# A change to a kernel

A Trainium2 kernel in raw Bass. Each change is traced through the code before it is run; then its result is given, and at the end why.

## The inputs

From the reference program:

~~~python
kernel_name = 'mk_perceiver_d1_seqx_r8_75bda9'
~~~

The reference program's inputs, by name, type and shape:

~~~text
x: float32 [16, 64, 128]
ctx_1024: float32 [16, 1601, 128]
L0_xattn_ln1_g: float32 [128]
L0_xattn_ln1_b: float32 [128]
L0_xattn_ln2_g: float32 [128]
L0_xattn_ln2_b: float32 [128]
L0_xattn_Wq: float32 [128, 1024]
L0_xattn_Wkv: float32 [128, 2048]
L0_xattn_Wo: float32 [1024, 128]
L0_attn_Wq: float32 [256, 128]
L0_attn_Wk: float32 [256, 128]
L0_attn_Wv: float32 [256, 128]
L0_attn_Wo: float32 [128, 256]
L0_attn_lq1: float32 [16, 8]
L0_attn_lk1: float32 [16, 8]
L0_attn_lq2: float32 [16, 8]
L0_attn_lk2: float32 [16, 8]
L0_attn_rms_scale: float32 [16]
L0_ffn_gate_w: float32 [8, 128]
L0_ffn_gate_b: float32 [8]
L0_ffn_expert_w: float32 [8, 128, 128]
L0_ffn_expert_b: float32 [8, 128]
~~~

## The kernel

This version passes the check below. Parts that the changes do not touch are left out, as marked.

~~~python
import concourse.bass as bass
from concourse import mybir
from contextlib import ExitStack
F32 = mybir.dt.float32
F16 = mybir.dt.float16
ALU = mybir.AluOpType
ACT = mybir.ActivationFunctionType
AX = mybir.AxisListType
B, NQ, D = 16, 64, 128
NCTX = 1601
H, DH = 16, 64
COLS = H * NQ
FULL = NCTX // 128
REST = NCTX - FULL * 128
TILES = FULL + 1
UNITS = TILES + 1
LAT = TILES
# ... lines 18 to 23 stand in the diff
SH, SD = 16, 8
NE = 8
class Turn:
    def __init__(self, off, i=None, step=2):
        self.off, self.i, self.step = off, i, step
    def plus(self, d):
        return Turn(self.off + d, self.i, self.step)
    def times(self, per, add=0):
        if self.i is None:
            return per * self.off + add
        return self.i * (self.step * per) + (per * self.off + add)
class Signal:
    def __init__(self, sem, per=1):
        self.sem, self.per = sem, per
# ... lines 38 to 43 stand in the diff
        ([], [("q", 2)]),
        ([("q", 3)], [("t", 0)]),
        ([("t", 1), ("sr", 0)], [("t", 2)]),
# ... lines 47 to 56 left out
BANK = bank_of_items()
assert BANK[("ol", 0)] != BANK[("ol", 1)]
STATS_AT = {0: range(0, 3), 1: range(3, 6), 2: range(6, 11), 3: range(11, 13)}
NORMALISE_AT = {6: range(0, 2), 7: range(2, 4), 8: range(4, 6), 9: range(6, 8), 10: range(8, 10), 11: range(10, 12),
                12: range(12, 13)}
PREP = ("q", "t", "m", "mt")
def rows_of(u):
    return 128 if u < FULL else (REST if u == FULL else NQ)
def perceiver(nc, x, ctx_in, ln1_g, ln1_b, ln2_g, ln2_b, Wq, Wkv, Wo, aWq, aWk, aWv, aWo,
              lq1, lk1, lq2, lk2, rms_scale, gate_w, gate_b, expert_w, expert_b, out):
    es = ExitStack()
    with es:
        def sb(name, shape, dt=F32):
            return es.enter_context(nc.sbuf_tensor(name, shape, dt))
        def sem(name, per=1):
            return Signal(es.enter_context(nc.semaphore(name)), per)
        ident = sb("ident", [128, 128])
# ... lines 74 to 86 stand in the diff
        q_hi = [part(2048 * p, 1024, F16) for p in range(2)]
        q_lo = [part(2048 * p + 1024, 1024, F16) for p in range(2)]
        p_hi = [part(4096 + 1024 * k, 512, F16) for k in range(NPB)]
        p_lo = [part(4608 + 1024 * k, 512, F16) for k in range(NPB)]
        o_sb = part(8192, 2048).rearrange("p (k n) -> p k n", k=2)
# ... lines 92 to 95 left out
        At = part(6144, 1024).rearrange("p (h m) -> p h m", m=64)
        AT = part(7168, 1024).rearrange("p (h n) -> p h n", n=128)
        prod = [part(8192 + 1024 * p, 1024).rearrange("p (e o) -> p e o", o=D) for p in range(2)]
# ... lines 99 to 115 stand in the diff
        ck_lo = [sb(f"ck_lo{p}", [NQ, D], F16) for p in range(2)]
        raw = [sb(f"raw{p}", [128, TILES, D]) for p in range(2)]
        xk_hi = [sb(f"xk_hi{p}", [128, TILES, D], F16) for p in range(2)]
# ... lines 119 to 121 left out
        srow = sb("srow", [1, COLS])
        attnT = sb("attnT", [128, B * NQ])
        st = sb("st", [128, 16, 6])
        sm = sb("sm", [128, 8, 16])
# ... lines 126 to 145 left out
        nlam = sb("nlam", [128, SH])
        mask = sb("mask", [128, NQ])
        gw_sb = sb("gw_sb", [NE, 128])
# ... lines 149 to 154 stand in the diff
        W = [es.enter_context(nc.psum_tensor(f"W{k}", [128, 512], F32)) for k in range(2)]
        ld_w = sem("ld_w")
        ld_gb = sem("ld_gb")
        ld_x = sem("ld_x")
# ... lines 159 to 164 stand in the diff
        dve_link = sem("dve_link")
        folded = sem("folded")
# ... lines 167 to 172 stand in the diff
        rstd_rdy = sem("rstd_rdy")
        rstd_ctx = sem("rstd_ctx")
        lat_rdy = sem("lat_rdy")
        lat_t = sem("lat_t")
# ... lines 177 to 182 stand in the diff
        pv_done = sem("pv_done", UNITS)
        oa_free = sem("oa_free")
        pe_item = {k: sem("pe_" + k, n) for k, n in
                   (("q", 4), ("t", 4), ("m", MAXIMA), ("mt", 2), ("sr", 1), ("bc", 2), ("pj", 1))}
        q_hi_done = sem("q_hi_done", 4)
        free = {"q": sem("q_lo_done", 4), "t": sem("t_copied", 4), "m": sem("m_reduced", MAXIMA),
# ... lines 189 to 199 stand in the diff
        srow_done = sem("srow_done")
        dve_step = sem("dve_step", 4)
        def pbuf(turn, u):
# ... lines 203 to 205 left out
        def load_raw(sp, turn):
            p = turn.off % 2
            b = turn.times(1)
            first = ctx_in[bass.ds(b, 1), 0:FULL * 128, :] if turn.i is not None else ctx_in[b:b + 1, 0:FULL * 128, :]
            last = ctx_in[bass.ds(b, 1), FULL * 128:NCTX, :] if turn.i is not None else ctx_in[b:b + 1, FULL * 128:NCTX, :]
            sp.dma_start(raw[p][:, 0:FULL, :],
# ... lines 212 to 225 stand in the diff
        def bn(turn, t):
            r = rows_of(t)
# ... lines 228 to 262 left out
        LAST = Turn(B - 1)
        def carry(pool, turn, site):
            if turn.i is not None:
                nc.gpsimd.tensor_tensor(carrier[:, site:site + 1], carrier[:, 14:15], carrier[:, 15:16], ALU.mult)
# ... lines 267 to 312 left out
        def small_weights_scalar(act):
            act.wait_ge(lam_in.sem, 1)
            nc.scalar.activation(lexp[:], lsum[:], ACT.Exp).then_inc(lam_exp.sem, 1)
            for g in range(5):
# ... lines 317 to 320 left out
                if g == 3:
                    act.wait_ge(rms_rdy.sem, 1)
                    nc.scalar.copy(wvaT[:], w[:, 0:256])
                    ins = nc.scalar.activation(woaT[:].rearrange("p c n -> p (c n)"), w[:, 256:512], ACT.Copy,
                                               scale=rmsc[:])
# ... lines 326 to 342 left out
        def bc(ap, n):
# ... lines 344 to 346 left out
            def link(ins):
                chain[0] += 1
                ins.then_inc(tail_dve.sem, 1)
                dve.wait_ge(tail_dve.sem, chain[0])
# ... lines 351 to 457 left out
        def tail_gpsimd(pool):
            def columns(t):
# ... lines 460 to 462 left out
                src = tile_cols(hT, t).rearrange("p (j n) -> p j n", j=2)
# ... lines 464 to 551 left out
        def tail_tensor(pe):
            mm = nc.tensor.matmul
            pe.wait_ge(free["pj"].sem, free["pj"].upto(LAST))
# ... lines 555 to 569 left out
                    pe.wait_ge(free["bc"].sem, free["bc"].upto(LAST, 1))
# ... lines 571 to 662 left out
            def expert_bias(t):
                if t >= 2:
# ... lines 665 to 670 stand in the diff
            for t in range(TB):
                ins = nc.tensor.transpose(OA[0:NE, t // 4, 128 * (t % 4):128 * (t % 4) + 128], lg[:, 8, t, :], ident[:])
# ... lines 673 to 681 left out
        def _(sp):
            with nc.allow_non_contiguous_dma(reason="columns of gains and biases"):
                for k, v in enumerate((ln1_g, ln1_b, ln2_g, ln2_b)):
                    sp.dma_start(gb[:, k:k + 1], v.rearrange("(p o) -> p o", o=1)).then_inc(ld_gb.sem, 16)
                for k, v in enumerate((ln1_g, ln2_g)):
                    sp.dma_start(g0row[0:1, k, :], v[0:1].rearrange("(o n) -> o n", o=1)).then_inc(ld_gb.sem, 16)
            sp.dma_start(lx[:], x.rearrange("b q d -> q b d")).then_inc(ld_x.sem, 16)
            sp.dma_start(wq_sb[:], Wq).then_inc(ld_w.sem, 16)
            sp.dma_start(wkv_sb[:], Wkv).then_inc(ld_w.sem, 16)
            sp.dma_start(wo_sb[:], Wo.rearrange("(n p) d -> p n d", p=128)).then_inc(ld_w.sem, 16)
            load_raw(sp, Turn(0))
            load_raw(sp, Turn(1))
            sp.dma_start(xres[:], x.rearrange("(t j) q d -> (j q) t d", j=2)).then_inc(ld_res.sem, 16)
            sp.wait_ge(padded.sem, 1)
            for j in range(4):
                for kind, wt, r0, r1 in ((0, aWq, 0, 16), (1, aWk, 0, 8), (2, aWk, 8, 16)):
                    src = wt.rearrange("(c j k) d -> j k c d", c=4, j=4)[j, r0:r1]
                    sp.dma_start(wpad[32 * j + r0:32 * j + r1, kind, :, :], src).then_inc(ld_a.sem, 16)
            sp.dma_start(wv_sb[:], aWv.rearrange("(c p) d -> p c d", p=128)).then_inc(ld_a.sem, 16)
            sp.dma_start(woa_sb[:], aWo).then_inc(ld_a.sem, 16)
            for k, v in enumerate((lq1, lk1, lq2, lk2)):
                sp.dma_start(lv[:, k, :], v.rearrange("h (o d) -> o (h d)", o=1).to_broadcast([128, 128]))\
                  .then_inc(ld_a.sem, 16)
            with nc.allow_non_contiguous_dma(reason="one scale per row"):
                for h in range(8):
                    sp.dma_start(rmsc[16 * h:16 * h + 16, :], rms_scale.rearrange("(p o) -> p o", o=1))\
# ... lines 708 to 720 stand in the diff
            sp.wait_ge(ex_out.sem, 16 * TB)
        @block.vector
        def _(dve):
            chain = [0]
            def link(ins):
                chain[0] += 1
                ins.then_inc(dve_link.sem, 1)
# ... lines 728 to 750 stand in the diff
                ins = nc.vector.tensor_scalar(fold[:, k, :], ident[:], gb[:, 2 * k:2 * k + 1], None, ALU.mult)
            link(ins)
            for k in range(2):
                ins = nc.vector.tensor_scalar(fold[0:1, k, :], ones[0:1, :], g0row[0:1, k, :], -1.0, ALU.mult, ALU.mult)
            link(ins)
# ... lines 756 to 785 stand in the diff
            dve.wait_ge(lat_cp.sem, 1)
            nc.vector.tensor_tensor(lT_lo[:], lT[:], lT_hi[:], ALU.subtract).then_inc(lat_lo.sem, 1)
            small_weights_vector(dve, link)
            def statistics(turn, u):
                if u == 0:
                    dve.wait_ge(ld_raw[turn.off % 2].sem, raw_loaded(turn))
                    if not (turn.i is None and turn.off == 0):
                        dve.wait_ge(normed.sem, normed.upto(turn.plus(-1)))
                for t in STATS_AT.get(u, ()):
                    ins = bn(turn, t)
                if u == 3:
                    k = [0]
                    def step(ins):
                        ins.then_inc(dve_step.sem, 1)
# ... lines 800 to 806 stand in the diff
                cols = slice(c * HALF, (c + 1) * HALF)
# ... lines 808 to 823 stand in the diff
                    if not (turn.i is None and turn.off < 2):
                        dve.wait_ge(pv_done.sem, pv_done.upto(turn.plus(-2), TILES - 1))
# ... lines 826 to 832 stand in the diff
                nc.vector.tensor_reduce(mx[:, r, c:c + 1], W[BANK[("m", n)]][:, 0:width], AX.X, ALU.max)\
                  .then_inc(free["m"].sem, 1)
                if n == MAXIMA - 1:
                    dve.wait_ge(free["m"].sem, free["m"].upto(turn, n))
                    if not (turn.i is None and turn.off == 0):
                        dve.wait_ge(pe_item["mt"].sem, pe_item["mt"].upto(turn.plus(-1), 1))
                    nc.vector.tensor_reduce(m16[:], mx[:], AX.X, ALU.max, negate=True).then_inc(m16_done.sem, 1)
            def low_part(turn, u):
                r, k = rows_of(u), pbuf(turn, u)
                dve.wait_ge(e_done.sem, e_done.upto(turn, u))
                src = S[0:r, 2 * (u % 2):2 * (u % 2) + 2, :].rearrange("p a n -> p (a n)")
                nc.vector.tensor_tensor(p_lo[k][0:r, :], src, p_hi[k][0:r, :], ALU.subtract)\
                  .then_inc(lo_done.sem, 1)
            def denominators(turn):
                dve.wait_ge(oa_free.sem, oa_free.upto(turn))
                dve.wait_ge(free["ol"].sem, free["ol"].upto(turn, 1))
                nc.vector.tensor_tensor(srow[:], o_sb[0:1, 0, :], o_sb[0:1, 1, :], ALU.add).then_inc(srow_done.sem, 1)
# ... lines 850 to 857 left out
            def scale_outputs(turn, k):
                dve.wait_ge(pe_item["bc"].sem, pe_item["bc"].upto(turn, k))
                cols = slice(k * HALF, (k + 1) * HALF)
                w = W[BANK[("bc", k)]][:]
                nc.vector.tensor_tensor(o_sb[:, 0, cols], w, o_sb[:, 0, cols], ALU.mult)
                nc.vector.tensor_tensor(o_sb[:, 1, cols], w, o_sb[:, 1, cols], ALU.mult)\
                  .then_inc(free["bc"].sem, 1)
            def slot(b, prep=True, post=True, stats=True):
                nxt, old = b.plus(1), b.plus(-1)
                for u in range(UNITS):
                    if stats:
                        statistics(b.plus(2), u)
                    for kind, k in PLAN[u][0] + PLAN[u][1]:
                        if kind == "q" and prep:
                            queries_low(nxt, k)
                        if kind == "m" and prep:
                            maxima(nxt, k)
                        if kind == "sr" and post:
                            reciprocals(old)
                        if kind == "bc" and post:
                            scale_outputs(old, k)
                    low_part(b, u)
# ... lines 880 to 893 stand in the diff
            for early, late in PLAN:
                for kind, k in early + late:
# ... lines 896 to 912 left out
        def _(pool):
# ... lines 914 to 924 left out
            for j in range(2):
                pool.wait_ge(consts.sem, 2 + j)
                nc.gpsimd.affine_select(out=mask[64 * j:64 * j + 64, :], in_=mask[64 * j:64 * j + 64, :],
                                        compare_op=ALU.is_ge, fill=-3e38, base=0,
                                        pattern=[[-1, NQ]], channel_multiplier=1).then_inc(consts.sem, 1)
# ... lines 930 to 935 left out
            for rnd in range(2):
                inverse_deviation(pool, rnd)
# ... lines 938 to 943 stand in the diff
                    lo, hi, f = token_group(xk_lo, turn, g), token_group(xk_hi, turn, g), token_group(raw, turn, g)
                    pool.wait_ge(split_hi.sem, split_hi.upto(turn, g))
                    nc.gpsimd.tensor_tensor(lo, f, hi, ALU.subtract).then_inc(split.sem, 1)
            def at64(t, turn):
                if turn.i is None:
                    return t[:, 64 * turn.off:64 * turn.off + 64]
                return t[:, bass.ds(turn.times(64), 64)]
# ... lines 951 to 954 left out
            def current_T(turn):
                p = turn.off % 2
                if not (turn.i is None and turn.off < 2):
                    pool.wait_ge(s_done.sem, s_done.upto(turn.plus(-2), LAT))
                carry(pool, turn, 6 + turn.off % 2)
                nc.gpsimd.tensor_copy(cT_hi[p][:], at64(lT_hi, turn))
                nc.gpsimd.tensor_copy(cT_lo[p][:], at64(lT_lo, turn)).then_inc(curT.sem, 1)
            def current_k(turn):
                p = turn.off % 2
                if not (turn.i is None and turn.off < 2):
                    pool.wait_ge(pv_done.sem, pv_done.upto(turn.plus(-2), LAT))
# ... lines 966 to 1009 stand in the diff
                nc.scalar.copy(q_hi[p][:, c * HALF:(c + 1) * HALF], W[BANK[("q", c)]][:]).then_inc(q_hi_done.sem, 1)
            def transposed(turn, g):
                act.wait_ge(pe_item["t"].sem, pe_item["t"].upto(turn, g))
                p, w = turn.off % 2, (512 if g < 3 else REST)
                src = W[BANK[("t", g)]][:].bitcast(F16)
                nc.scalar.copy(xT_hi[p][:, 512 * g:512 * g + w], src[:, 0:w])
                nc.scalar.copy(xT_lo[p][:, 512 * g:512 * g + w], src[:, 512:512 + w]).then_inc(free["t"].sem, 1)
            def shift_row(turn, k):
                act.wait_ge(pe_item["mt"].sem, pe_item["mt"].upto(turn, k))
                nc.scalar.copy(q_hi[turn.off % 2][0:1, k * HALF:(k + 1) * HALF], W[BANK[("mt", k)]][0:1, :])\
                  .then_inc(free["mt"].sem, 1)
            def exponentials(turn, u):
# ... lines 1022 to 1025 left out
                src = S[0:r, 2 * (u % 2):2 * (u % 2) + 2, :].rearrange("p a n -> p (a n)")
                nc.scalar.activation(p_hi[k][0:r, :], src, ACT.Exp, scale=sigma[0:r, 0:1])
                nc.scalar.activation(src, src, ACT.Exp, scale=sigma[0:r, 0:1]).then_inc(e_done.sem, 1)
            def outputs(turn):
                act.wait_ge(pv_done.sem, pv_done.upto(turn, TILES - 1))
                nc.scalar.copy(o_sb[:, 0, :], OA[:].rearrange("p a n -> p (a n)")).then_inc(oa_free.sem, 1)
            def latent_outputs(turn):
                act.wait_ge(pv_done.sem, pv_done.upto(turn, LAT))
                for k in range(2):
                    nc.scalar.copy(o_sb[:, 1, k * HALF:(k + 1) * HALF], W[BANK[("ol", k)]][:])\
                      .then_inc(free["ol"].sem, 1)
            def projected(turn):
# ... lines 1038 to 1044 stand in the diff
                    queries_high(nxt, k)
                if kind == "t" and prep:
# ... lines 1047 to 1055 stand in the diff
                    last = u == UNITS - 1
                    if last:
                        for item in early:
                            side_item(item, nxt, old, prep, post)
                    exponentials(b, u)
                    if u == 0 and post:
                        outputs(old)
                    if u == LATENTS_AT and post:
# ... lines 1064 to 1069 stand in the diff
            slot(Turn(0), post=False)
            with act.Fori(0, B // 2 - 2) as i:
# ... lines 1072 to 1081 stand in the diff
        def _(pe):
# ... lines 1083 to 1112 stand in the diff
            def bank_free(item, turn):
                bank = BANK[item]
                if bank in last_user:
                    (kind, k), t = last_user[bank]
                    pe.wait_ge(free[kind].sem, free[kind].upto(t, k))
                last_user[bank] = (item, turn)
            def side_item(item, turn):
                kind, k = item
                w, p = W[BANK[item]], turn.off % 2
# ... lines 1122 to 1131 stand in the diff
                    for t in (range(4 * k, 4 * k + 4) if k < 3 else [FULL]):
                        r = rows_of(t)
                        for x_, o in ((xk_hi, 0), (xk_lo, 512)):
# ... lines 1135 to 1151 stand in the diff
                if kind == "mt":
                    pe.wait_ge(m16_done.sem, m16_done.upto(turn))
                    for j in range(4):
                        ins = mm(w[0:1, 128 * j:128 * j + 128], m16[:, 4 * k + j:4 * k + j + 1], ident16[:],
                                 start=True, stop=True)
# ... lines 1157 to 1172 stand in the diff
                if not (turn.i is None and turn.off == 0 and u < 2):
                    pe.wait_ge(lo_done.sem, lo_done.upto(turn, u - 2))
                if u == 0:
                    pe.wait_ge(free["mt"].sem, free["mt"].upto(turn, 1))
                    pe.wait_ge(free["q"].sem, free["q"].upto(turn, 3))
# ... lines 1178 to 1181 left out
                cols = [slice(qc + HALF * k, qc + HALF * k + HALF) for k in range(2)]
# ... lines 1183 to 1193 left out
            def weigh(turn, u):
# ... lines 1195 to 1198 left out
                if u < LAT:
                    hi, lo, first, last = xk_hi[p][0:r, u, :], xk_lo[p][0:r, u, :], u == 0, u == TILES - 1
                    dst = [OA[:, k, :] for k in range(2)]
                else:
                    pe.wait_ge(curk.sem, curk.upto(turn))
                    hi, lo, first, last = ck_hi[p][:], ck_lo[p][:], True, True
                    for k in range(2):
                        bank_free(("ol", k), turn)
                    dst = [W[BANK[("ol", k)]][:] for k in range(2)]
                ph, pl = p_hi[kb], p_lo[kb]
                cols = [slice(HALF * k, HALF * k + HALF) for k in range(2)]
# ... lines 1210 to 1216 left out
            def slot(b, prep=True, post=True):
                nxt, old = b.plus(1), b.plus(-1)
                last_user.clear()
                for k in range(2):
                    last_user[BANK[("mt", k)]] = (("mt", k), b)
                def side_items(items):
                    for item in items:
                        if item[0] in PREP and prep:
                            side_item(item, nxt)
                        if item[0] not in PREP and post:
                            side_item(item, old)
                for u in range(UNITS):
                    scores(b, u)
                    side_items(PLAN[u][0])
                    if u >= 2:
                        weigh(b, u - 2)
                    elif post and u == 0:
                        weigh(old, TILES - 1)
                    elif post and u == LATENTS_AT:
                        weigh(old, LAT)
                    side_items(PLAN[u][1])
# ... lines 1238 to 1268 left out
        args.append(nc.dram_tensor(name, a.shape, mybir.dt.from_np(a.dtype), kind="ExternalInput").ap())
# ... lines 1270 to 1272 left out
~~~

## The check

Each version is built for the chip and then run in the instruction-level simulator with its race detector on. The run must end, and the outputs must be finite and agree with the reference within bounds. A version can fail by a data race, a semaphore race, a deadlock, NaN or inf, wrong values, a read of memory that it has not written, or a refusal by the build. The simulator fills memory that was never written with NaN and refuses most reads of bytes that still belong to an earlier tile. The race detector takes semaphore waits and drains, with what follows from them, as order. Queue order serves between TensorE's matmuls and transposes, except in the row-tile case below; on another engine it does not order a compute instruction's write after an earlier compute instruction's read, whatever the distance. It also counts as data races, when nothing orders them, two engines on one PSUM bank and 32-partition quadrant, reads included; two matmuls from different row tiles of one tiling mode into one bank and quadrant; and two Pool instructions in which different Q7 cores both read or both write the same 16 partitions, the cores being counted from each operand's start partition. A wait on an engine's compute instruction covers its earlier compute instructions. Most reads of SBUF or PSUM bytes last written under another tensor's name are refused, padding included.

## Change 1, to the kernel above

~~~diff
--- before.py
+++ after.py
@@ -18,6 +18,8 @@
 HALF = COLS // 2
 GROUPS = 4
 EPS = 1e-5
+OSCALE = 1024.0
+WMAX = 32768.0
 QMAX = 64.0
 NPB = 4
 TB = 8
@@ -38,6 +40,12 @@
     def upto(self, turn, k=0):
         return turn.times(self.per, k + 1)
 MAXIMA = 32
+LONG = [(r, c) for c in range(3) for r in range(8)]
+SHORT = [(r, 3) for r in range(8)]
+M_ORDER = LONG[0:3] + SHORT[0:1]
+for _k in range(7):
+    M_ORDER += LONG[3 * _k + 3:3 * _k + 5] + SHORT[_k + 1:_k + 2] + LONG[3 * _k + 5:3 * _k + 6]
+assert sorted(M_ORDER) == sorted(LONG + SHORT)
 def two(k):
     return [("m", 2 * k), ("m", 2 * k + 1)]
 PLAN = [([("q", 0), ("q", 1)], []),
@@ -74,13 +82,15 @@
         ident16 = sb("ident16", [128, 128], F16)
         ones = sb("ones", [128, 128])
         ones16 = sb("ones16", [1, 64], F16)
+        oscale = sb("oscale", [1, 1])
         region = sb("region", [128, 10 * 1024])
         def part(start, size, dt=F32):
             v = region[:, start:start + size]
             return v if dt == F32 else v.bitcast(dt)
         wq_sb = part(0, 1024)
         wkv_sb = part(1024, 2048)
-        wo_sb = part(3072, 1024).rearrange("p (n d) -> p n d", d=128)
+        wo_sb = part(9216, 1024).rearrange("p (n d) -> p n d", d=128)
+        G = part(0, 4096).rearrange("p (h c) -> p h c", h=H)
         wqT = part(4096, 1024).rearrange("p (n d) -> p n d", d=128)
         wkT = part(5120, 2048).rearrange("p (n d) -> p n d", d=256)
         wvT = part(7168, 2048).rearrange("p (n d) -> p n d", d=256)
@@ -99,17 +109,19 @@
         gb = sb("gb", [128, 4])
         g0row = sb("g0row", [1, 2, 1])
         fold = sb("fold", [128, 2, 128])
-        G = sb("G", [128, H, 256])
-        WO = sb("WO", [128, H, 256])
-        amax = sb("amax", [128, 2])
+        G_hi = sb("G_hi", [128, H, 256], F16)
+        G_lo = sb("G_lo", [128, H, 256], F16)
+        WO_hi = sb("WO_hi", [128, H, 256], F16)
+        WO_lo = sb("WO_lo", [128, H, 256], F16)
+        amax = sb("amax", [128, 6])
         sigma = sb("sigma", [128, 2])
+        wscale = sb("wscale", [128, 2])
         lx = sb("lx", [NQ, B, D])
         lk_hi = sb("lk_hi", [NQ, B, D], F16)
         lk_lo = sb("lk_lo", [NQ, B, D], F16)
         lT = sb("lT", [128, B * NQ])
         lT_hi = sb("lT_hi", [128, B * NQ], F16)
         lT_lo = sb("lT_lo", [128, B * NQ], F16)
-        cT = sb("cT", [128, NQ])
         cT_hi = [sb(f"cT_hi{p}", [128, NQ], F16) for p in range(2)]
         cT_lo = [sb(f"cT_lo{p}", [128, NQ], F16) for p in range(2)]
         ck_hi = [sb(f"ck_hi{p}", [NQ, D], F16) for p in range(2)]
@@ -149,6 +161,8 @@
         gwT = sb("gwT", [128, NE])
         gbias = sb("gbias", [128, NE])
         ew = sb("ew", [128, NE, 128])
+        o_hi = lT[:].bitcast(F16).rearrange("p (c n) -> p c n", c=2)
+        o_lo = ew[:].rearrange("p e o -> p (e o)").bitcast(F16).rearrange("p (c n) -> p c n", c=2)
         eb = sb("eb", [NE, 128])
         S = es.enter_context(nc.psum_tensor("S", [128, 4, 512], F32))
         OA = es.enter_context(nc.psum_tensor("OA", [128, 2, 512], F32))
@@ -159,6 +173,7 @@
         ld_res = sem("ld_res")
         ld_raw = [sem(f"ld_raw{p}") for p in range(2)]
         ld_a = sem("ld_a")
+        ld_ew = sem("ld_ew")
         consts = sem("consts")
         padded = sem("padded")
         pool_link = sem("pool_link")
@@ -167,6 +182,10 @@
         pe_w = sem("pe_w")
         ev_w = sem("ev_w")
         amax_rdy = sem("amax_rdy")
+        wscale_rdy = sem("wscale_rdy")
+        wo_lo_done = sem("wo_lo_done")
+        g_hi_rdy = sem("g_hi_rdy")
+        sigma_rdy = sem("sigma_rdy")
         amax_all = sem("amax_all")
         g_rdy = sem("g_rdy")
         var_rdy = sem("var_rdy")
@@ -177,6 +196,7 @@
         lat_cp = sem("lat_cp")
         lat_hi = sem("lat_hi")
         lat_lo = sem("lat_lo")
+        rstd_step = sem("rstd_step")
         s_done = sem("s_done", UNITS)
         e_done = sem("e_done", UNITS)
         lo_done = sem("lo_done", UNITS)
@@ -189,11 +209,12 @@
                 "mt": sem("m_row", 2), "ol": sem("ol_copied", 2), "sr": sem("recip_done"),
                 "bc": sem("o_scaled", 2), "pj": sem("pj_copied", 1)}
         diag_done = sem("diag_done", 2)
+        o_hi_done = sem("o_hi_done", 2)
+        o_split = sem("o_split", 2)
         stats_ok = sem("stats_ok")
         normed = sem("normed")
         split_hi = sem("split_hi", GROUPS)
         split = sem("split", GROUPS)
-        cur32 = sem("cur32")
         curT = sem("curT")
         curk = sem("curk")
         m16_done = sem("m16_done")
@@ -212,14 +233,18 @@
                          first.rearrange("o (p t) d -> p (o t) d", t=FULL)).then_inc(ld_raw[p].sem, 16)
             sp.dma_start(raw[p][0:REST, FULL, :],
                          last.rearrange("o p d -> p (o d)")).then_inc(ld_raw[p].sem, 16)
-        LD_A = 16 * (12 + 2 + 4 + 8 + 4)
-        def stats_combine(P, n, link):
+        FOLDS = 3 * H // 2
+        fold_banks = [W[0][:, 0:256], W[1][:, 0:256], OA[:, 0, 0:256], OA[:, 1, 0:256]]
+        def fold_bank(n):
+            return fold_banks[n % 4]
+        LD_A = 16 * (12 + 2 + 4 + 8 + 3)
+        def stats_combine(P, n, link, half=0.5):
             mean_e, var_e, mean_o, var_o = (st[0:P, 0:n, k] for k in (1, 2, 4, 5))
             c = lambda k: sm[0:P, k, 0:n]
             nc.vector.tensor_tensor(c(2), mean_e, mean_o, ALU.subtract)
             nc.vector.tensor_tensor(c(3), var_e, var_o, ALU.add)
             link(nc.vector.tensor_tensor(c(4), mean_e, mean_o, ALU.add))
-            nc.vector.tensor_scalar(c(0), c(4), 0.5, None, ALU.mult)
+            nc.vector.tensor_scalar(c(0), c(4), half, None, ALU.mult)
             link(nc.vector.tensor_tensor(c(5), c(2), c(2), ALU.mult))
             link(nc.vector.scalar_tensor_tensor(c(6), c(5), 32.0, c(3), ALU.mult, ALU.add))
             return nc.vector.tensor_scalar(c(7), c(6), 1.0 / D, EPS, ALU.mult, ALU.add)
@@ -665,6 +690,7 @@
                     pe.wait_ge(ex_b.sem, t - 1)
                 mm(W[t % 2][:, 0:128], gT[:, 128 * t:128 * t + 128], eb[:], start=True, stop=True)\
                     .then_inc(ex_mm.sem, 1)
+            pe.wait_ge(ld_ew.sem, 16)
             experts(0)
             experts(1)
             wait(pe, "gates", Turn(0))
@@ -708,13 +734,14 @@
                       .then_inc(ld_a.sem, 16)
             sp.dma_start(gw_sb[:], gate_w).then_inc(ld_a.sem, 16)
             sp.dma_start(gbias[:], gate_b.rearrange("(o e) -> o e", o=1).to_broadcast([128, NE])).then_inc(ld_a.sem, 16)
-            sp.dma_start(ew[:], expert_w.rearrange("e d o -> d e o")).then_inc(ld_a.sem, 16)
             sp.dma_start(eb[:], expert_b).then_inc(ld_a.sem, 16)
             with sp.Fori(0, B // 2 - 1) as i:
                 for off in (2, 3):
                     n = Turn(off, i)
                     sp.wait_ge(split.sem, split.upto(n.plus(-2), GROUPS - 1))
                     load_raw(sp, n)
+            sp.wait_ge(free["pj"].sem, free["pj"].upto(LAST))
+            sp.dma_start(ew[:], expert_w.rearrange("e d o -> d e o")).then_inc(ld_ew.sem, 16)
             for t in range(TB):
                 sp.wait_ge(ex_add.sem, t + 1)
                 sp.dma_start(out[2 * t:2 * t + 2].rearrange("j q d -> (j q) d"), xb[:, t, :]).then_inc(ex_out.sem, 16)
@@ -728,23 +755,9 @@
                 dve.wait_ge(dve_link.sem, chain[0])
             nc.vector.memset(st[:], 0.0)
             nc.vector.memset(ones[:], 1.0)
+            nc.vector.memset(oscale[:], 1.0 / OSCALE)
             link(nc.vector.memset(ones16[:], 1.0))
             dve.wait_ge(consts.sem, 1)
-            dve.wait_ge(ld_x.sem, 16)
-            for rnd in range(2):
-                for b in range(B):
-                    ins = nc.vector.bn_stats(st[0:NQ, b, :], lx[:, b, :])
-                link(ins)
-                stats_combine(NQ, B, link).then_inc(var_rdy.sem, 1)
-                dve.wait_ge(rstd_rdy.sem, rnd + 1)
-                for b in range(B):
-                    ins = nc.vector.tensor_scalar(lx[:, b, :], lx[:, b, :], sm[0:NQ, 0, b:b + 1],
-                                                  sm[0:NQ, 1, b:b + 1], ALU.subtract, ALU.mult)
-                link(ins)
-            link(nc.vector.memset(lx[:, :, 0:1], 1.0))
-            nc.vector.tensor_copy(lk_hi[:], lx[:]).then_inc(lat_rdy.sem, 1)
-            dve.wait_ge(lat_rdy.sem, 1)
-            nc.vector.tensor_tensor(lk_lo[:], lx[:], lk_hi[:], ALU.subtract).then_inc(lat_lo.sem, 1)
             dve.wait_ge(ld_gb.sem, 96)
             dve.wait_ge(consts.sem, 2)
             for k in range(2):
@@ -756,30 +769,53 @@
             for k in range(2):
                 ins = nc.vector.tensor_copy(fold[:, k, 0:1], gb[:, 2 * k + 1:2 * k + 2])
             ins.then_inc(folded.sem, 1)
-            for n in range(24):
-                dve.wait_ge(pe_w.sem, n + 1)
-                hp, kind = n // 3, n % 3
-                dst = (wqT[:, hp, :], wkT[:, hp, :], wvT[:, hp, :])[kind]
-                src = W[n % 2][:, 128:256] if kind == 0 else W[n % 2][:, 0:256]
-                nc.vector.tensor_copy(dst, src).then_inc(ev_w.sem, 1)
-            for n in range(24, 24 + 2 * H):
-                dve.wait_ge(pe_w.sem, n + 1)
-                h, kind = (n - 24) // 2, n % 2
-                if kind == 0:
-                    ins = nc.vector.tensor_scalar(G[:, h, :], W[n % 2][:, 0:256], DH ** -0.5, None, ALU.mult)
-                else:
-                    ins = nc.vector.tensor_copy(WO[:, h, :], W[n % 2][:, 0:256])
-                ins.then_inc(ev_w.sem, 1)
-            dve.wait_ge(ev_w.sem, 24 + 2 * H)
+            dve.wait_ge(ld_x.sem, 16)
+            for rnd in range(2):
+                for b in range(B):
+                    ins = nc.vector.bn_stats(st[0:NQ, b, :], lx[:, b, :])
+                link(ins)
+                stats_combine(NQ, B, link).then_inc(var_rdy.sem, 1)
+                if rnd == 1:
+                    dve.wait_ge(ev_w.sem, FOLDS)
+                    nc.vector.tensor_reduce(amax[:, 0:1], wvT[:].rearrange("p n c -> p (n c)"), AX.X, ALU.max,
+                                            apply_absolute_value=True)
+                    nc.vector.tensor_reduce(amax[:, 1:2], wo_sb[:].rearrange("p n c -> p (n c)"), AX.X, ALU.max,
+                                            apply_absolute_value=True).then_inc(amax_rdy.sem, 1)
+                dve.wait_ge(rstd_rdy.sem, rnd + 1)
+                for b in range(B):
+                    ins = nc.vector.tensor_scalar(lx[:, b, :], lx[:, b, :], sm[0:NQ, 0, b:b + 1],
+                                                  sm[0:NQ, 1, b:b + 1], ALU.subtract, ALU.mult)
+                link(ins)
+            nc.vector.memset(lx[:, :, 0:1], 1.0).then_inc(lat_rdy.sem, 1)
+            dve.wait_ge(amax_all.sem, 1)
+            link(nc.vector.tensor_tensor(wscale[:, 1:2], amax[:, 3:4], amax[:, 4:5], ALU.mult))
+            link(nc.vector.tensor_scalar(wscale[:, 1:2], wscale[:, 1:2], 1e-30, DH / WMAX, ALU.max, ALU.mult))
+            link(nc.vector.reciprocal(wscale[:, 0:1], wscale[:, 1:2]))
+            nc.vector.tensor_scalar(wscale[:, 1:2], wscale[:, 1:2], 1.0 / OSCALE, None, ALU.mult)\
+              .then_inc(wscale_rdy.sem, 1)
+            dve.wait_ge(ev_w.sem, FOLDS + H)
             link(nc.vector.tensor_tensor(G[:, :, 128:129], G[:, :, 128:129], G[:, :, 0:1], ALU.subtract))
             link(nc.vector.memset(G[:, :, 0:1], 0.0))
-            nc.vector.tensor_reduce(amax[:, 0:1], G[:].rearrange("p h c -> p (h c)"), AX.X, ALU.max,
+            nc.vector.tensor_reduce(amax[:, 2:3], G[:].rearrange("p h c -> p (h c)"), AX.X, ALU.max,
                                     apply_absolute_value=True).then_inc(amax_rdy.sem, 1)
-            dve.wait_ge(amax_all.sem, 1)
-            link(nc.vector.tensor_scalar(sigma[:, 0:1], amax[:, 1:2], 1e-30, 129.0 / QMAX, ALU.max, ALU.mult))
-            link(nc.vector.reciprocal(sigma[:, 1:2], sigma[:, 0:1]))
-            nc.vector.tensor_scalar(G[:].rearrange("p h c -> p (h c)"), G[:].rearrange("p h c -> p (h c)"),
-                                    sigma[:, 1:2], None, ALU.mult).then_inc(g_rdy.sem, 1)
+            dve.wait_ge(lat_rdy.sem, 1)
+            link(nc.vector.tensor_copy(lk_hi[:], lx[:]))
+            nc.vector.tensor_tensor(lk_lo[:], lx[:], lk_hi[:], ALU.subtract).then_inc(lat_lo.sem, 1)
+            dve.wait_ge(amax_all.sem, 2)
+            link(nc.vector.tensor_scalar(sigma[:, 0:1], amax[:, 5:6], 1e-30, 129.0 / QMAX, ALU.max, ALU.mult))
+            nc.vector.reciprocal(sigma[:, 1:2], sigma[:, 0:1]).then_inc(sigma_rdy.sem, 1)
+            dve.wait_ge(sigma_rdy.sem, 1)
+            for k in range(2):
+                dve.wait_ge(g_hi_rdy.sem, k + 1)
+                h = slice(8 * k, 8 * k + 8)
+                nc.vector.scalar_tensor_tensor(G_lo[:, h].rearrange("p h c -> p (h c)"),
+                                               G[:, h].rearrange("p h c -> p (h c)"), sigma[:, 1:2],
+                                               G_hi[:, h].rearrange("p h c -> p (h c)"), ALU.mult, ALU.subtract)\
+                  .then_inc(g_rdy.sem, 1)
+            for h in range(H):
+                dve.wait_ge(ev_w.sem, FOLDS + H + h + 1)
+                nc.vector.scalar_tensor_tensor(WO_lo[:, h, :], fold_bank(FOLDS + H + h), wscale[:, 0:1],
+                                               WO_hi[:, h, :], ALU.mult, ALU.subtract).then_inc(wo_lo_done.sem, 1)
             dve.wait_ge(lat_t.sem, 1)
             nc.vector.tensor_copy(lT[:], S[:, 0:2, :].rearrange("p a n -> p (a n)")).then_inc(lat_cp.sem, 1)
             dve.wait_ge(lat_hi.sem, 1)
@@ -800,7 +836,7 @@
                         dve.wait_ge(dve_step.sem, dve_step.upto(turn, k[0]))
                         k[0] += 1
                     step(ins)
-                    last = stats_combine(128, TILES, step)
+                    last = stats_combine(128, TILES, step, half=-0.5)
                     last.then_inc(stats_ok.sem, 1)
             def queries_low(turn, c):
                 dve.wait_ge(q_hi_done.sem, q_hi_done.upto(turn, c))
@@ -808,16 +844,6 @@
                 p = turn.off % 2
                 nc.vector.tensor_tensor(q_lo[p][:, cols], W[BANK[("q", c)]][:], q_hi[p][:, cols], ALU.subtract)\
                   .then_inc(free["q"].sem, 1)
-            def normalise(turn, tiles):
-                if tiles[0] == 0:
-                    dve.wait_ge(rstd_ctx.sem, rstd_ctx.upto(turn))
-                x_ = raw[turn.off % 2]
-                for t in tiles:
-                    r = rows_of(t)
-                    ins = nc.vector.tensor_scalar(x_[0:r, t, :], x_[0:r, t, :], sm[0:r, 0, t:t + 1],
-                                                  sm[0:r, 1, t:t + 1], ALU.subtract, ALU.mult)
-                if tiles[-1] == TILES - 1:
-                    ins.then_inc(normed.sem, 1)
             def split_high(turn, g):
                 if g == 0:
                     dve.wait_ge(normed.sem, normed.upto(turn))
@@ -826,7 +852,7 @@
                 nc.vector.tensor_copy(token_group(xk_hi, turn, g), token_group(raw, turn, g)).then_inc(split_hi.sem, 1)
             def maxima(turn, n):
                 dve.wait_ge(pe_item["m"].sem, pe_item["m"].upto(turn, n))
-                c, r = n // 8, n % 8
+                r, c = M_ORDER[n]
                 if n == 0 and not (turn.i is None and turn.off == 0):
                     dve.wait_ge(m16_done.sem, m16_done.upto(turn.plus(-1)))
                 width = 512 if c < 3 else REST + NQ
@@ -880,14 +906,11 @@
                     if prep and u < 2:
                         split_high(nxt, 2 * u)
                         split_high(nxt, 2 * u + 1)
-                    if stats and u in NORMALISE_AT:
-                        normalise(b.plus(2), NORMALISE_AT[u])
                     if u == 2 and post:
                         denominators(old)
             for n in range(2):
                 for u in range(4):
                     statistics(Turn(n), u)
-                normalise(Turn(n), range(TILES))
                 if n == 0:
                     for g in range(GROUPS):
                         split_high(Turn(0), g)
@@ -938,6 +961,9 @@
             def inverse_deviation_ctx(turn):
                 pool.wait_ge(stats_ok.sem, stats_ok.upto(turn))
                 nc.gpsimd.tensor_tensor(sm[:, 1, 0:TILES], sm[:, 7, 0:TILES], mhalf[:, 0:TILES], ALU.pow)\
+                  .then_inc(rstd_step.sem, 1)
+                pool.wait_ge(rstd_step.sem, rstd_step.upto(turn))
+                nc.gpsimd.tensor_tensor(sm[:, 2, 0:TILES], sm[:, 0, 0:TILES], sm[:, 1, 0:TILES], ALU.mult)\
                   .then_inc(rstd_ctx.sem, 1)
             def split_tokens(turn):
                 for g in range(GROUPS):
@@ -966,44 +992,79 @@
                 carry(pool, turn, 8 + turn.off % 2)
                 nc.gpsimd.tensor_copy(ck_hi[p][:], at_batch(lk_hi, turn))
                 nc.gpsimd.tensor_copy(ck_lo[p][:], at_batch(lk_lo, turn)).then_inc(curk.sem, 1)
-            def current_32(turn):
-                if not (turn.i is None and turn.off < 1):
-                    pool.wait_ge(pe_item["q"].sem, pe_item["q"].upto(turn.plus(-1), 3))
-                carry(pool, turn, 10 + turn.off % 2)
-                nc.gpsimd.tensor_copy(cT[:], at64(lT, turn)).then_inc(cur32.sem, 1)
-            def slot(b, prep=True, stats=True):
+            def outputs_low(turn):
+                for k in range(2):
+                    cols = slice(k * HALF, (k + 1) * HALF)
+                    pool.wait_ge(o_hi_done.sem, o_hi_done.upto(turn, k))
+                    nc.gpsimd.tensor_tensor(o_lo[:, :, cols], o_sb[:, :, cols], o_hi[:, :, cols], ALU.subtract)\
+                      .then_inc(o_split.sem, 1)
+            def slot(b, prep=True, post=True, stats=True):
                 if prep:
+                    current_T(b.plus(1))
                     split_tokens(b.plus(1))
-                    current_T(b.plus(1))
                     current_k(b.plus(1))
                 if stats:
-                    current_32(b.plus(2))
                     inverse_deviation_ctx(b.plus(2))
-            pool.wait_ge(amax_rdy.sem, 1)
-            nc.gpsimd.partition_all_reduce(amax[:, 1:2], amax[:, 0:1], 128, bass.bass_isa.ReduceOp.max)\
-              .then_inc(amax_all.sem, 1)
+                if post:
+                    outputs_low(b.plus(-1))
+            for k, (c0, c1) in enumerate(((0, 2), (2, 3))):
+                pool.wait_ge(amax_rdy.sem, k + 1)
+                nc.gpsimd.partition_all_reduce(amax[:, 3 + c0:3 + c1], amax[:, c0:c1], 128, bass.bass_isa.ReduceOp.max)\
+                  .then_inc(amax_all.sem, 1)
+            inverse_deviation_ctx(Turn(0))
             pool.wait_ge(lat_lo.sem, 2)
-            pool.wait_ge(lat_cp.sem, 1)
-            current_32(Turn(0))
             current_T(Turn(0))
             current_k(Turn(0))
-            inverse_deviation_ctx(Turn(0))
             split_tokens(Turn(0))
             inverse_deviation_ctx(Turn(1))
-            current_32(Turn(1))
-            slot(Turn(0))
+            slot(Turn(0), post=False)
             with pool.Fori(0, B // 2 - 2) as i:
                 slot(Turn(1, i))
                 slot(Turn(2, i))
             slot(Turn(B - 3))
             slot(Turn(B - 2), stats=False)
+            slot(Turn(B - 1), prep=False, stats=False)
+            outputs_low(LAST)
             tail_gpsimd(pool)
         @block.scalar
         def _(act):
+            for n in range(FOLDS + H):
+                act.wait_ge(pe_w.sem, n + 1)
+                if n < FOLDS:
+                    hp, kind = n // 3, n % 3
+                    dst = (wqT[:, hp, :], wkT[:, hp, :], wvT[:, hp, :])[kind]
+                    ins = nc.scalar.copy(dst, fold_bank(n)[:, 128:256] if kind == 0 else fold_bank(n))
+                else:
+                    ins = nc.scalar.activation(G[:, n - FOLDS, :], fold_bank(n), ACT.Copy, scale=DH ** -0.5)
+                ins.then_inc(ev_w.sem, 1)
             act.wait_ge(lat_cp.sem, 1)
             nc.scalar.copy(lT_hi[:], lT[:]).then_inc(lat_hi.sem, 1)
-            act.wait_ge(g_rdy.sem, 1)
+            act.wait_ge(sigma_rdy.sem, 1)
+            for k in range(2):
+                h = slice(8 * k, 8 * k + 8)
+                nc.scalar.activation(G_hi[:, h].rearrange("p h c -> p (h c)"), G[:, h].rearrange("p h c -> p (h c)"),
+                                     ACT.Copy, scale=sigma[:, 1:2]).then_inc(g_hi_rdy.sem, 1)
+            act.wait_ge(wscale_rdy.sem, 1)
+            for h in range(H):
+                act.wait_ge(pe_w.sem, FOLDS + H + h + 1)
+                nc.scalar.activation(WO_hi[:, h, :], fold_bank(FOLDS + H + h), ACT.Copy, scale=wscale[:, 0:1])\
+                  .then_inc(ev_w.sem, 1)
+            act.wait_ge(wo_lo_done.sem, H)
             small_weights_scalar(act)
+            def normalise(turn, tiles):
+                if tiles[0] == 0:
+                    act.wait_ge(rstd_ctx.sem, rstd_ctx.upto(turn))
+                x_ = raw[turn.off % 2]
+                for t in tiles:
+                    r = rows_of(t)
+                    ins = nc.scalar.activation(x_[0:r, t, :], x_[0:r, t, :], ACT.Identity, bias=sm[0:r, 2, t:t + 1],
+                                               scale=sm[0:r, 1, t:t + 1])
+                if tiles[-1] == TILES - 1:
+                    ins.then_inc(normed.sem, 1)
+            def outputs_high(turn, k):
+                act.wait_ge(free["bc"].sem, free["bc"].upto(turn, k))
+                cols = slice(k * HALF, (k + 1) * HALF)
+                nc.scalar.copy(o_hi[:, :, cols], o_sb[:, :, cols]).then_inc(o_hi_done.sem, 1)
             def queries_high(turn, c):
                 act.wait_ge(pe_item["q"].sem, pe_item["q"].upto(turn, c))
                 p = turn.off % 2
@@ -1038,7 +1099,8 @@
                 act.wait_ge(pe_item["pj"].sem, pe_item["pj"].upto(turn))
                 dst = attnT[:, 64 * turn.off:64 * turn.off + 64] if turn.i is None \
                     else attnT[:, bass.ds(turn.times(64), 64)]
-                nc.scalar.copy(dst, W[BANK[("pj", 0)]][:, 0:NQ]).then_inc(free["pj"].sem, 1)
+                nc.scalar.activation(dst, W[BANK[("pj", 0)]][:, 0:NQ], ACT.Copy, scale=wscale[:, 1:2])\
+                  .then_inc(free["pj"].sem, 1)
             def side_item(item, nxt, old, prep, post):
                 kind, k = item
                 if kind == "q" and prep:
@@ -1047,9 +1109,11 @@
                     transposed(nxt, k)
                 if kind == "mt" and prep:
                     shift_row(nxt, k)
+                if kind == "bc" and post:
+                    outputs_high(old, k)
                 if kind == "pj" and post:
                     projected(old)
-            def slot(b, prep=True, post=True):
+            def slot(b, prep=True, post=True, stats=True):
                 nxt, old = b.plus(1), b.plus(-1)
                 for u in range(UNITS):
                     early, late = PLAN[u]
@@ -1064,6 +1128,10 @@
                         latent_outputs(old)
                     for item in (late if last else early + late):
                         side_item(item, nxt, old, prep, post)
+                    if stats and u in NORMALISE_AT:
+                        normalise(b.plus(2), NORMALISE_AT[u])
+            for n in range(2):
+                normalise(Turn(n), range(TILES))
             for early, late in PLAN:
                 for item in early + late:
                     side_item(item, Turn(0), None, True, False)
@@ -1072,10 +1140,12 @@
                 slot(Turn(1, i))
                 slot(Turn(2, i))
             slot(Turn(B - 3))
-            slot(Turn(B - 2))
-            slot(Turn(B - 1), prep=False)
+            slot(Turn(B - 2), stats=False)
+            slot(Turn(B - 1), prep=False, stats=False)
             outputs(Turn(B - 1))
             latent_outputs(Turn(B - 1))
+            for k in range(2):
+                outputs_high(LAST, k)
             projected(Turn(B - 1))
             tail_scalar(act)
         @block.tensor
@@ -1083,30 +1153,36 @@
             mm = nc.tensor.matmul
             pe.wait_ge(folded.sem, 1)
             pe.wait_ge(ld_w.sem, 48)
-            for n in range(24):
+            for n in range(FOLDS):
                 hp, kind = n // 3, n % 3
-                if n >= 2:
-                    pe.wait_ge(ev_w.sem, n - 1)
+                if n >= 4:
+                    pe.wait_ge(ev_w.sem, n - 3)
                 w = (wq_sb[:, 128 * hp:128 * hp + 128], wkv_sb[:, 128 * hp:128 * hp + 128],
                      wkv_sb[:, H * DH + 128 * hp:H * DH + 128 * hp + 128])[kind]
-                mm(W[n % 2][:, 0:256], w, fold[:].rearrange("p k d -> p (k d)"), start=True, stop=True)\
+                mm(fold_bank(n), w, fold[:].rearrange("p k d -> p (k d)"), start=True, stop=True)\
                     .then_inc(pe_w.sem, 1)
-            for n in range(24, 24 + 2 * H):
-                h, kind = (n - 24) // 2, n % 2
-                pe.wait_ge(ev_w.sem, max(n - 1, 24))
+            for n in range(FOLDS, FOLDS + H):
+                h = n - FOLDS
+                pe.wait_ge(ev_w.sem, max(n - 3, FOLDS))
                 r = slice(64 * (h % 2), 64 * (h % 2) + 64)
-                if kind == 0:
-                    mm(W[n % 2][:, 0:256], wqT[r, h // 2, :], wkT[r, h // 2, :], start=True, stop=True)\
-                        .then_inc(pe_w.sem, 1)
-                else:
-                    mm(W[n % 2][:, 0:128], wvT[r, h // 2, 0:128], wo_sb[r, h // 2, :], start=True, stop=True)
-                    mm(W[n % 2][:, 128:256], wvT[r, h // 2, 128:256], wo_sb[r, h // 2, :], start=True, stop=True)\
-                        .then_inc(pe_w.sem, 1)
+                mm(fold_bank(n), wqT[r, h // 2, :], wkT[r, h // 2, :], start=True, stop=True).then_inc(pe_w.sem, 1)
             pe.wait_ge(lat_rdy.sem, 1)
             for b in range(B):
                 ins = nc.tensor.transpose(S[:, b // 8, 64 * (b % 8):64 * (b % 8) + 64], lx[:, b, :], ident[0:NQ, 0:NQ])
             ins.then_inc(lat_t.sem, 1)
-            pe.wait_ge(g_rdy.sem, 1)
+            for h in range(H):
+                n = FOLDS + H + h
+                if h < 4:
+                    pe.wait_ge(ev_w.sem, n - 3)
+                else:
+                    pe.wait_ge(wo_lo_done.sem, h - 3)
+                r = slice(64 * (h % 2), 64 * (h % 2) + 64)
+                for c in (0, 128):
+                    ins = mm(fold_bank(n)[:, c:c + 128], wvT[r, h // 2, c:c + 128], wo_sb[r, h // 2, :],
+                             start=True, stop=True)
+                ins.then_inc(pe_w.sem, 1)
+            pe.wait_ge(wo_lo_done.sem, H)
+            pe.wait_ge(g_rdy.sem, 2)
             pe.wait_ge(consts.sem, 2)
             small_weights_tensor(pe)
             last_user = {}
@@ -1122,10 +1198,12 @@
                 bank_free(item, turn)
                 if kind == "q":
                     if k == 0:
-                        pe.wait_ge(cur32.sem, cur32.upto(turn))
+                        pe.wait_ge(curT.sem, curT.upto(turn))
                     for j in range(8):
-                        h, c = 8 * (k % 2) + j, 128 * (k // 2)
-                        ins = mm(w[:, 64 * j:64 * j + 64], G[:, h, c:c + 128], cT[:], start=True, stop=True)
+                        h, c, dst = 8 * (k % 2) + j, 128 * (k // 2), w[:, 64 * j:64 * j + 64]
+                        mm(dst, G_hi[:, h, c:c + 128], cT_hi[p][:], start=True, stop=False)
+                        mm(dst, G_hi[:, h, c:c + 128], cT_lo[p][:], start=False, stop=False)
+                        ins = mm(dst, G_lo[:, h, c:c + 128], cT_hi[p][:], start=False, stop=True)
                 if kind == "t":
                     pe.wait_ge(split.sem, split.upto(turn, k))
                     w16 = w[:].bitcast(F16)
@@ -1135,17 +1213,15 @@
                             c = o + 128 * (t - 4 * k)
                             ins = nc.tensor.transpose(w16[:, c:c + r], x_[p][0:r, t, :], ident16[0:r, 0:r])
                 if kind == "m":
-                    c, r = k // 8, k % 8
+                    r, c = M_ORDER[k]
                     if k == 0:
                         pe.wait_ge(q_hi_done.sem, q_hi_done.upto(turn, 3))
-                    if r == 0:
+                    if M_ORDER[k] in ((0, 0), (0, 1), (0, 2), (0, 3)):
                         pe.wait_ge(free["t"].sem, free["t"].upto(turn, c))
                     rows = q_hi[p][:, 128 * r:128 * r + 128]
                     if c < 3:
                         ins = mm(w[:], rows, xT_hi[p][:, 512 * c:512 * c + 512], start=True, stop=True)
                     else:
-                        if r == 0:
-                            pe.wait_ge(curT.sem, curT.upto(turn))
                         mm(w[:, 0:REST], rows, xT_hi[p][:, 1536:1536 + REST], start=True, stop=True)
                         ins = mm(w[:, REST:REST + NQ], q_hi[p][:, COLS + 128 * r:COLS + 128 * r + 128], cT_hi[p][:],
                                  start=True, stop=True)
@@ -1157,16 +1233,19 @@
                 if kind == "sr":
                     pe.wait_ge(srow_done.sem, srow_done.upto(turn))
                     for j in range(8):
-                        ins = mm(w[:, j:j + 1], srow[:, 128 * j:128 * j + 128], ones[0:1, 0:1], start=True, stop=True)
+                        ins = mm(w[:, j:j + 1], srow[:, 128 * j:128 * j + 128], oscale[:], start=True, stop=True)
                 if kind == "bc":
                     pe.wait_ge(diag_done.sem, diag_done.upto(turn, k))
                     ins = mm(w[:], ones[:], diag[:, k].rearrange("p j n -> p (j n)"), start=True, stop=True)
                 if kind == "pj":
-                    pe.wait_ge(free["bc"].sem, free["bc"].upto(turn, 1))
-                    for h in range(H):
-                        for c in range(2):
-                            ins = mm(w[:, 0:NQ], WO[:, h, 128 * c:128 * c + 128], o_sb[:, c, 64 * h:64 * h + 64],
-                                     start=(h == 0 and c == 0), stop=(h == H - 1 and c == 1))
+                    pe.wait_ge(o_split.sem, o_split.upto(turn, 1))
+                    for n in range(2 * H):
+                        h, c = n // 2, n % 2
+                        whi, wlo = (t_[:, h, 128 * c:128 * c + 128] for t_ in (WO_hi, WO_lo))
+                        ohi, olo = (t_[:, c, 64 * h:64 * h + 64] for t_ in (o_hi, o_lo))
+                        mm(w[:, 0:NQ], whi, ohi, start=n == 0, stop=False)
+                        mm(w[:, 0:NQ], whi, olo, start=False, stop=False)
+                        ins = mm(w[:, 0:NQ], wlo, ohi, start=False, stop=n == 2 * H - 1)
                 ins.then_inc(pe_item[kind].sem, 1)
             def scores(turn, u):
                 p, r = turn.off % 2, rows_of(u)
~~~

### Trace

1. Hunks in order.
- Constants OSCALE, WMAX; M_ORDER, an interleaving of 24 LONG and 8 SHORT maxima.
- `oscale` added; `wo_sb` moves to region 9216..10240; `G` becomes region 0..4096.
- G_hi, G_lo, WO_hi, WO_lo in F16; `amax` six wide; `wscale`; `cT` removed.
- `o_hi` views lT, `o_lo` views ew.
- Semaphores ld_ew, wscale_rdy, wo_lo_done, g_hi_rdy, sigma_rdy, rstd_step, o_hi_done, o_split added; cur32 removed.
- FOLDS=24, four fold banks (W0, W1, OA0, OA1); LD_A has 3 instead of 4; stats_combine takes `half`.
- SP: the ew load moves to the end; PE waits ld_ew.
- DVE prologue reordered; normalise leaves DVE.
- Pool: mean times rstd, outputs_low, slot order, two all-reduces.
- ACT: fold evacuation, G_hi, WO_hi, normalise, outputs_high, scaled projected.
- PE: four-bank folding, late WO products, three-term q and pj matmuls.

2. M_ORDER: 3+1 entries, then 7 rounds of 2+1+1 give 4+28 = 32. LONG uses 0:3, then 3k+3..3k+5 up to k=6, which ends at 24; SHORT uses 0 to 7. The assert holds. LONG is ordered c first, so (0,c) is the first entry of each c, and the `free["t"]` wait for c comes before the other rows of c.

3. Region in the prologue. G (0..4096) lies over wq_sb (0..1024) and wkv_sb (1024..3072). Does ACT write G before PE has read those? ACT's first G write is at n=24 after `act.wait_ge(pe_w.sem, n + 1)`, 25; a wait on an engine's compute instruction covers its earlier compute instructions, so all 24 fold reads are finished. wo_sb at 9216 adjoins wvT, which ends at 9216. All these names are views of one tensor `region`.

4. Fold banks on PE. Trip n=4 waits `ev_w` 1, which is ACT's read of bank 0 at n=0. n=23 waits 20, the read of n=19, same bank 3. n=24 waits max(21,24)=24, so all of wqT, wkT and wvT are written. n=39 waits 36, the read of n=35. For WO, h=0 (n=40) waits 37, the read of n=36, and h=4 waits wo_lo_done 1, the DVE read of h=0, which itself followed ACT's read through `ev_w` 41. Row tiles: h%2 fixes the row tile and n%4 the bank, so one bank keeps one row parity throughout. No conflict here.

5. DVE prologue, early part. ident and gb give `fold`, then `folded`. That now precedes the latent statistics, so PE and ACT can fold while DVE works. In rnd 1 DVE waits `ev_w` 24: PE needs folded and ld_w, ACT needs pe_w; neither needs DVE further. `amax[:, 0:1]` and `amax[:, 1:2]` are written and `amax_rdy` becomes 1. `rstd_rdy` 2 needs Pool's second inverse_deviation, fed by `var_rdy` 2, which was incremented earlier. The lx normalise is linked, the memset of column 0 raises `lat_rdy` to 1.

6. Pool runs `enumerate(((0, 2), (2, 3)))`: k=0 waits amax_rdy 1, writes amax 3:5, amax_all=1. DVE then computes wscale, each dependent pair linked, and increments wscale_rdy. DVE waits `ev_w` 24+16=40: ACT's loop has `range(FOLDS + H)`, 40 increments, and PE issues those 40 without waiting on DVE after `folded`. It passes. The G column edits are linked, amax[:, 2:3] is written, amax_rdy=2, and Pool's k=1 writes amax[:, 5:6], amax_all=2. The lk_hi and lk_lo lines only need lat_rdy. sigma[:, 0:1] is linked, the reciprocal raises `sigma_rdy` to 1.

7. Who raises `g_hi_rdy`? DVE next executes, at k=0, `dve.wait_ge(g_hi_rdy.sem, k + 1)`, needing 1. The only printed increment is on ACT: `ACT.Copy, scale=sigma[:, 1:2]).then_inc(g_hi_rdy.sem, 1)`. ACT's order after its 40 evacuations is:
`act.wait_ge(lat_cp.sem, 1)`
`nc.scalar.copy(lT_hi[:], lT[:]).then_inc(lat_hi.sem, 1)`
`act.wait_ge(sigma_rdy.sem, 1)`
then the G_hi loop. So ACT needs lat_cp=1 before G_hi.

8. Who raises `lat_cp`? DVE: `nc.vector.tensor_copy(lT[:], S[:, 0:2, :]...).then_inc(lat_cp.sem, 1)`. In DVE's stream it stands after the G_lo loop (waits g_hi_rdy 1 and 2) and after the WO_lo loop of 16 trips. The first of those waits is the one of step 7. Values at the stop: sigma_rdy=1, g_hi_rdy=0, lat_cp=0. DVE waits for ACT, ACT waits for DVE. The Trainium skill says each engine has its own instruction stream and that ScalarE and VectorE queues are strict FIFO, so neither can reach past its wait.

9. Could another engine increment lat_cp? Pool's printed lines hold no increment of it, and PE's printed prologue increments only pe_w, lat_t and what follows. The DVE lines up to the copy stand wholly in the diff and hold no other increment. In the old code the copy likewise came late on DVE, but it waited there for nothing that ACT gives after lat_cp: DVE itself evacuated, and g_rdy came from DVE. The change added the ACT dependence above the copy while the ACT wait stayed above G_hi. The cycle is closed by printed lines.

10. PE at that point: it has done the transposes (lat_t=1), issues WO h=0 to 3 (waits ev_w 37 to 40, available), then at h=4 waits wo_lo_done 1, which DVE never reaches. Pool, past amax_all 2, waits `stats_ok` for Turn(0), also from DVE later. SP's loop waits on split. Everything stalls.

11. Does something fail earlier? Candidates before the stop: the in-place write of wscale[:, 1:2] after its read by the reciprocal is linked; the amax columns that Pool and DVE write are disjoint; the lx memset follows a link. ACT's evacuations and DVE's reduces over wvT are ordered by ev_w 24. `o_hi` over lT, `o_lo` over ew and the late ew load lie beyond the stop: the ew DMA waits `free["pj"]` of LAST, after the last o_lo read, and LD_A counts gw, gbias and eb, which is 3. No earlier fault is found.

12. Forecast: the hang is certain on every schedule, since both waits are unconditional and occur once in the prologue. DVE stops at g_hi_rdy, ACT at lat_cp, and the run is expected to end as a deadlock before the first slot begins.

Verdict before the run: it deadlocks (chance of passing: 3 in 100).

### Result

The version deadlocked.

~~~text
DeadlockException: Deadlock detected!
simulate(): machine quiescent with 67 timeline(s) still parked — deadlock:
  core 0 I-1773: parked on SemWait { wait: SyncWait { sync_type: semaphore, id: 155, ant_name: Some("stats_ok"), wait_mode: sem_ge_imm, wait_value: Some(1), wait_reg: None }, receive_overhead_ns: 35 }
  core 0 I-2198: parked on SemWait { wait: SyncWait { sync_type: semaphore, id: 127, ant_name: Some("lat_cp"), wait_mode: sem_ge_imm, wait_value: Some(1), wait_reg: None }, receive_overhead_ns: 8 }
[cut]
~~~

## Trying a fix

Steps 7 and 8 found this fault. I-2198, parked on `lat_cp` for 1, is ACT ahead of its G_hi loop; I-1773, on `stats_ok` for 1, is Pool's downstream wait. DVE's `g_hi_rdy` wait is not in the cut print. A repair can supply `lat_cp` before DVE needs ACT's G_hi.

~~~diff
--- before.py
+++ after.py
@@ -802,4 +802,6 @@
             link(nc.vector.tensor_copy(lk_hi[:], lx[:]))
             nc.vector.tensor_tensor(lk_lo[:], lx[:], lk_hi[:], ALU.subtract).then_inc(lat_lo.sem, 1)
+            dve.wait_ge(lat_t.sem, 1)
+            nc.vector.tensor_copy(lT[:], S[:, 0:2, :].rearrange("p a n -> p (a n)")).then_inc(lat_cp.sem, 1)
             dve.wait_ge(amax_all.sem, 2)
             link(nc.vector.tensor_scalar(sigma[:, 0:1], amax[:, 5:6], 1e-30, 129.0 / QMAX, ALU.max, ALU.mult))
@@ -817,6 +819,4 @@
                 nc.vector.scalar_tensor_tensor(WO_lo[:, h, :], fold_bank(FOLDS + H + h), wscale[:, 0:1],
                                                WO_hi[:, h, :], ALU.mult, ALU.subtract).then_inc(wo_lo_done.sem, 1)
-            dve.wait_ge(lat_t.sem, 1)
-            nc.vector.tensor_copy(lT[:], S[:, 0:2, :].rearrange("p a n -> p (a n)")).then_inc(lat_cp.sem, 1)
             dve.wait_ge(lat_hi.sem, 1)
             dve.wait_ge(lat_cp.sem, 1)
~~~

PE's transposes need only `lat_rdy` and the 40 evacuations, so `lat_t` arrives before DVE needs G_hi. DVE then gives `lat_cp`, ACT copies `lT_hi` and reaches G_hi, and both split loops can run. No semaphore count or space total changes, and the S read moves ahead of PE's `wo_lo_done` wait. The remaining risk is a fault in the slots or left-out small-weight code that the hang hid; passing is more likely than not. Chance of passing: 77 in 100.

The patched version passed the check.

The run confirms that the cycle is gone and that the hang hid no fault the check finds; the patched version was not run on a chip. It cures the fault. The forecast's "need only `lat_rdy` and the 40 evacuations" is false: PE waits for `folded`, `ld_w`, `lat_rdy` and `ev_w` up to 36. DVE's sigma and G_lo work now stands behind the transposes. Moving ACT's `lat_cp` wait and `lT_hi` copy below both the G_hi and the WO_hi loop would also break the cycle, by the printed code; that was not run. Between the two loops they would hang again, since DVE's WO_lo loop, ahead of its copy, waits for `ev_w` from WO_hi.

## Why change 1 failed

Rule, from the code: a wait must not stand ahead of the instruction on which its own increment depends.

The same copy in the old kernel was safe because the vector engine evacuated the folds and made `g_rdy` itself; before the copy it needed nothing that the scalar engine gave after `lat_cp`.

A chip would hang too: the skill page on PSUM calls the ScalarE and VectorE queues strict FIFO, and the waits are unconditional. Not run.

The trace in hindsight. Steps 7 and 8 decided it and hold. Step 10 put Pool at its wait for Turn(0), and the message agrees. Step 9 closes other sources of the missing increment on printed lines; the parked wait settles that doubt. Its claim that the DVE lines up to the copy stand wholly in the diff is not exact: lines 751 to 755, which build `fold`, are printed only with the kernel, and they hold no increment of `lat_cp`. Step 5 rests on left-out lines for what raises `rstd_rdy`; the patched version, which keeps that part, passes and so settles it. Steps 3, 4 and 11 found no other fault, and the passing run shows none.

To carry over. When work moves from one engine to another in a prologue, list each engine's waits in program order and check that no wait on the new helper stands above an increment that the helper itself waits for first.
